# A change to a kernel

A Trainium2 kernel in Tile. Each change is traced through the code before it is run; then its result is given, and at the end why.

## The inputs

From the reference program:

~~~python
kernel_name = 'mk_recurrent_d1_jaxref_r4_5720d6'
~~~

The reference program's inputs, by name, type and shape:

~~~text
L0_attn_x: float32 [2, 2048, 256]
L0_attn_Ws: float32 [16, 256]
L0_attn_bs: float32 [16]
L0_attn_Wi: float32 [16, 256]
L0_attn_bi: float32 [16]
L0_attn_Wo: float32 [256, 16]
L0_attn_bo: float32 [256]
L0_attn_Wg: float32 [256, 256]
L0_attn_bg: float32 [256]
L0_attn_ln_w: float32 [256]
L0_attn_ln_b: float32 [256]
L0_attn_A: float32 [16, 16]
L0_ffn_input_ids: int32 [2, 128]
L0_ffn_gate_w: float32 [16, 256]
L0_ffn_gate_b: float32 [16]
L0_ffn_w13: float32 [16, 256, 256]
L0_ffn_w2: float32 [16, 256, 128]
L0_ffn_w13_s: float32 [256, 256]
L0_ffn_w2_s: float32 [256, 128]
~~~

## The kernel

This version passes the check below.

~~~python
from contextlib import ExitStack
import concourse.bass as bass
import concourse.tile as tile
from concourse import mybir
from concourse.masks import make_identity, make_upper_triangular
from concourse._compat import with_exitstack
F32 = mybir.dt.float32
F16 = mybir.dt.float16
I32 = mybir.dt.int32
U32 = mybir.dt.uint32
AF = mybir.ActivationFunctionType
ALU = mybir.AluOpType
AX = mybir.AxisListType
LN_EPS = 1e-5
TOPK = 4
ROUTE_SCALE = 2.5
WARM = (8, 1)
OTHERS = (1, 1)
KEEP = (0, 8, 8, 0)
PACES = (0.8, 0.6, 0.5)
NPACE = (0.5, 0.9)
FPACE = (0.9, 0.8)
RPACE = (0.8, 0.4)
LATER = 2
SPACE = 0.5
RSQRT_GUESS = 1597463007.0
@with_exitstack
def kernel_body(
    ctx: ExitStack,
    tc: tile.TileContext,
    x: bass.AP,
    WsT: bass.AP,
    bs: bass.AP,
    WiT: bass.AP,
    bi: bass.AP,
    WoT: bass.AP,
    bo: bass.AP,
    WgT: bass.AP,
    bg: bass.AP,
    ln_w: bass.AP,
    ln_b: bass.AP,
    AT: bass.AP,
    gwT: bass.AP,
    gb: bass.AP,
    w13T: bass.AP,
    w2T: bass.AP,
    w13sT: bass.AP,
    w2sT: bass.AP,
    out: bass.AP,
):
    nc = tc.nc
    B, S, D = x.shape
    N = AT.shape[0]
    E = gwT.shape[1]
    I = w2T.shape[1]
    P = 128
    NC = D // P
    NG = 4
    J = B * S // (NG * P)
    L = 32
    LATE = 12
    CH = P * J // L
    T = 2 * P
    STARTS = (0, J, 20, 28)
    JT = [b - a for a, b in zip(STARTS, STARTS[1:] + (NG * J,))]
    RP = [jt * P for jt in JT]
    NT = [jt * TOPK + E for jt in JT]
    MT = [40, 56, 42, 24]
    PARTS = range(len(JT))
    JM, NM = max(JT), max(NT)
    FETCH = (7, 9, 0, 1)
    ONE = N
    assert B == 2 and NC == 2 and I == P and J == 8 and N == 16 and max(RP) <= 4096
    const = ctx.enter_context(tc.tile_pool(name="const", bufs=1))
    keep = ctx.enter_context(tc.tile_pool(name="keep", bufs=4))
    work = ctx.enter_context(tc.tile_pool(name="work", bufs=2))
    small = ctx.enter_context(tc.tile_pool(name="small", bufs=1))
    ps_gu = ctx.enter_context(tc.tile_pool(name="ps_gu", bufs=2, space=bass.MemoryType.PSUM))
    ps_y = ctx.enter_context(tc.tile_pool(name="ps_y", bufs=2, space=bass.MemoryType.PSUM))
    ps_t = ctx.enter_context(tc.tile_pool(name="ps_t", bufs=2, space=bass.MemoryType.PSUM))
    ps_r = ctx.enter_context(tc.tile_pool(name="ps_r", bufs=1, space=bass.MemoryType.PSUM))
    ps_b = ctx.enter_context(tc.tile_pool(name="ps_b", bufs=1, space=bass.MemoryType.PSUM))
    dram = ctx.enter_context(tc.tile_pool(name="dram", bufs=1, space=bass.MemoryType.DRAM))
    ctx.enter_context(tc.manual_schedule())
    def quarter(t, g):
        half = S // 2
        return t[g // 2, (g % 2) * half : (g % 2 + 1) * half, :].rearrange("(p j) d -> p j d", j=J)
    def place(g, j):
        i = g * J + j
        h = max(h for h in PARTS if STARTS[h] <= i)
        return h, i - STARTS[h]
    def within(g, j0, j1):
        while j0 < j1:
            h, at = place(g, j0)
            j2 = min(j1, j0 + JT[h] - at)
            yield h, at, j0, j2
            j0 = j2
    xs, ys, scattered = {}, {}, {}
    for h in PARTS:
        xs[h] = dram.tile([(NT[h] + E) * P, D], F32, tag=f"xs{h}", name=f"xs_{h}")
        ys[h] = dram.tile([NT[h] * P, D], F32, tag=f"ys{h}", name=f"ys_{h}")
        scattered[h] = []
    def pair_of(rows, t):
        return rows.rearrange("(t p) d -> p t d", p=P)[:, t : t + 2, :]
    def one_of(rows, t):
        return rows[t * P : (t + 1) * P, :]
    xn = {}
    def home(shape, name, *keys):
        at = PLACES[keys]
        return keep.tile(shape, F32, tag=f"big{at}", name=name, bufs=1)
    PLACES = {("xn", g): g for g in range(NG)}
    PLACES.update({("xnT", g): NG + g for g in range(NG)})
    PLACES.update({("gate", 0): 2 * NG, ("gate", 1): NG, ("gate", 2): NG + 1, ("gate", 3): NG + 2})
    PLACES.update({("oh", h): 2 * NG + 1 for h in PARTS})
    def load_x(g):
        xn[g] = home([P, J, D], f"xn_{g}", "xn", g)
        for j in range(0, J, 2):
            nc.sync.dma_start(out=xn[g][:, j : j + 2, :], in_=quarter(x, g)[:, j : j + 2, :])
    warm = const.tile([P, 1], F32, name="warm")
    nc.vector.memset(warm, 0.0)
    nc.scalar.activation(warm, warm, AF.Silu)
    load_x(0)
    gw = const.tile([P, NC, E], F32, name="gw")
    nc.scalar.dma_start(out=gw, in_=gwT.rearrange("(c p) e -> p c e", p=P))
    gbb = const.tile([P, E], F32, name="gbb")
    nc.scalar.dma_start(out=gbb, in_=gb.broadcast_to([P, E]))
    lnw = const.tile([P, NC, 1], F32, name="lnw")
    nc.scalar.dma_start(out=lnw, in_=ln_w.rearrange("(c p) o -> p c o", p=P))
    wsw = const.tile([P, NC, N], F32, name="wsw")
    nc.scalar.dma_start(out=wsw, in_=WsT.rearrange("(c p) n -> p c n", p=P))
    wiw = const.tile([P, NC, N], F32, name="wiw")
    nc.scalar.dma_start(out=wiw, in_=WiT.rearrange("(c p) n -> p c n", p=P))
    lnb = const.tile([P, NC, 1], F32, name="lnb")
    nc.scalar.dma_start(out=lnb, in_=ln_b.rearrange("(c p) o -> p c o", p=P))
    wg = const.tile([P, NC, D], F32, name="wg")
    nc.scalar.dma_start(out=wg, in_=WgT.rearrange("(c p) e -> p c e", p=P))
    brow = work.tile([1, D + 2 * N], F32, tag="yt", name="brow")
    nc.scalar.dma_start(out=brow[:, 0:D], in_=bg)
    nc.scalar.dma_start(out=brow[:, D : D + N], in_=bs)
    nc.scalar.dma_start(out=brow[:, D + N : D + 2 * N], in_=bi)
    gin = const.tile([P, NC, E + N], F32, name="gin")
    ident = const.tile([P, P], F32, name="ident")
    make_identity(nc, ident)
    ones = const.tile([P, P], F32, name="ones")
    nc.gpsimd.memset(ones, 1.0)
    iota_e = const.tile([P, E, JM], F16, name="iota_e")
    nc.gpsimd.iota(iota_e, pattern=[[1, E], [0, JM]], base=0, channel_multiplier=0,
                   allow_small_or_imprecise_dtypes=True)
    iota_p = const.tile([P, 1], F32, name="iota_p")
    nc.gpsimd.iota(iota_p, pattern=[[1, 1]], base=0, channel_multiplier=1,
                   allow_small_or_imprecise_dtypes=True)
    before = const.tile([P, P], F32, name="before")
    make_upper_triangular(nc, before, diag=False)
    going = {}
    for n in sorted(set(JT)):
        going[n] = const.tile([P, E, n], F16, name=f"going_{n}")
        nc.gpsimd.memset(going[n], 1.0)
        nc.gpsimd.memset(going[n][:, :, 0:1], 0.0)
    u_tok = const.tile([P, J, NG, 32], F32, name="u_tok")
    nc.gpsimd.memset(u_tok, 0.0)
    nc.gpsimd.memset(u_tok[:, :, :, ONE : ONE + 1], 40.0)
    a_bd = const.tile([P, P], F32, name="a_bd")
    nc.gpsimd.memset(a_bd, 0.0)
    h_in = const.tile([P, CH], F32, name="h_in")
    nc.gpsimd.memset(h_in, 0.0)
    tick = const.tile([1, 1], F32, name="tick")
    bcat = const.tile([P, D + N], F32, name="bcat")
    w13s = const.tile([P, NC, 2 * I], F32, name="w13s")
    w2s = const.tile([P, D], F32, name="w2s")
    w13 = const.tile([P, E, NC, 2 * I], F32, name="w13")
    w2 = const.tile([P, E, D], F32, name="w2")
    wob = const.tile([P, D], F32, name="wob")
    def load_shared():
        nc.sync.dma_start(out=w13s, in_=w13sT.rearrange("(c p) f -> p c f", p=P))
        nc.sync.dma_start(out=w2s, in_=w2sT)
    def load_experts():
        for e in range(0, E, 4):
            for c in range(NC):
                nc.sync.dma_start(
                    out=w13[:, e : e + 4, c, :],
                    in_=w13T[e : e + 4, c * P : (c + 1) * P, :].rearrange("e p f -> p e f"),
                )
            nc.sync.dma_start(
                out=w2[:, e : e + 4, :], in_=w2T[e : e + 4].rearrange("e p f -> p e f")
            )
    def load_others():
        for g in range(NG):
            nc.sync.dma_start(out=a_bd[32 * g : 32 * g + N, 32 * g : 32 * g + N], in_=AT)
            nc.sync.dma_start(out=wob[32 * g : 32 * g + N, :], in_=WoT)
            nc.sync.dma_start(out=wob[32 * g + ONE : 32 * g + ONE + 1, :], in_=bo)
    def input_weights():
        nc.vector.tensor_copy(gin[:, :, 0:E], gw)
        nc.vector.tensor_add(wsw, wsw, wiw)
        for c in range(NC):
            nc.vector.tensor_scalar_mul(gin[:, c, E : E + N], wsw[:, c, :], lnw[:, c, :])
    def weights():
        nc.vector.tensor_add(brow[:, D : D + N], brow[:, D : D + N], brow[:, D + N : D + 2 * N])
        lnb_r = work.tile([P, NC, P], F32, tag="yt", name="lnb_r")
        for c in range(NC):
            nc.scalar.activation(lnb_r[:, c, :], ones, AF.Copy, scale=lnb[:, c, :])
        yield 0.6
        pb = ps_t.tile([P, 512], F32, tag="xt", name="pb")
        for rhs, w, at in ((wg, D, 0), (wsw, N, D)):
            for c in range(NC):
                nc.tensor.matmul(
                    pb[:, at : at + w], lhsT=lnb_r[:, c, :], rhs=rhs[:, c, :],
                    start=(c == 0), stop=False,
                )
            nc.tensor.matmul(
                pb[:, at : at + w], lhsT=ones[0:1, :], rhs=brow[:, at : at + w],
                start=False, stop=True,
            )
        nc.scalar.copy(bcat, pb[:, 0 : D + N])
        for c in range(NC):
            nc.scalar.activation(wg[:, c, :], wg[:, c, :], AF.Copy, scale=lnw[:, c, :])
        yield 1.0
    gate, hhs, sc, rs2, xnT = {}, {}, {}, {}, {}
    def rsqrt(rs, v, h):
        bits = small.tile(list(v.shape), I32, tag="bits", name="bits")
        t = small.tile(list(v.shape), F32, tag="t", name="t")
        nc.vector.tensor_single_scalar(bits, v.bitcast(I32), 1, op=ALU.logical_shift_right)
        nc.vector.tensor_scalar_mul(h, v, -0.5)
        nc.vector.tensor_scalar(rs.bitcast(I32), bits, -1.0, RSQRT_GUESS, ALU.mult, ALU.add)
        for _ in range(3):
            yield 0.5
            nc.vector.tensor_mul(t, rs, rs)
            nc.vector.tensor_mul(t, t, h)
            nc.vector.scalar_tensor_tensor(rs, t, 1.5, rs, ALU.add, ALU.mult)
        yield 0.2
    def norms(segs, hurry=False):
        tiles = [(g, j) for g, j0, j1 in segs for j in range(j0, j1)]
        n, name = len(tiles), "_".join(f"{g}{j0}" for g, j0, _ in segs)
        st = small.tile([P, n, 6], F32, tag="st", name=f"st_{name}")
        mv = small.tile([P, n, 2], F32, tag="mv", name=f"mv_{name}")
        for i, (g, j) in enumerate(tiles):
            nc.vector.bn_stats(st[:, i, :], xn[g][:, j, :])
            nc.vector.bn_aggr(mv[:, i, :], st[:, i, :])
            if i % 2:
                yield 1.1
        v = small.tile([P, 2, n], F32, tag="v", name=f"v_{name}")
        h = small.tile([P, 2, n], F32, tag="h", name=f"h_{name}")
        rs = small.tile([P, 2, n], F32, tag="rs", name=f"rs_{name}", bufs=4)
        i = 0
        for g, j0, j1 in segs:
            rs2[g, j0, j1] = rs[:, 1, i : i + j1 - j0]
            for j in range(j0, j1):
                rs2[g, j] = rs[:, 1, i : i + 1]
                i += 1
        def second():
            nc.vector.reciprocal(v[:, 1, :], v[:, 0, :])
            nc.vector.tensor_mul(v[:, 1, :], v[:, 1, :], mv[:, :, 1])
            nc.vector.tensor_scalar_add(v[:, 1, :], v[:, 1, :], LN_EPS)
        nc.vector.tensor_scalar_add(v[:, 0, :], mv[:, :, 1], LN_EPS)
        if hurry:
            yield from rsqrt(rs[:, 0, :], v[:, 0, :], h[:, 0, :])
        else:
            second()
            yield from rsqrt(rs, v, h)
            shift = small.tile([P, n], F32, tag="shift", name=f"shift_{name}")
            nc.vector.scalar_tensor_tensor(
                shift, mv[:, :, 0], -1.0, rs[:, 0, :], ALU.mult, ALU.mult
            )
        for i, (g, j) in enumerate(tiles):
            if hurry or i % 2:
                nc.vector.tensor_scalar(
                    xn[g][:, j, :], xn[g][:, j, :], mv[:, i, 0:1], rs[:, 0, i : i + 1],
                    ALU.subtract, ALU.mult,
                )
            else:
                nc.scalar.activation(
                    xn[g][:, j, :], xn[g][:, j, :], AF.Identity,
                    bias=shift[:, i : i + 1], scale=rs[:, 0, i : i + 1],
                )
            if i % 2:
                yield 0.7
        if hurry:
            input_weights()
            second()
            yield from rsqrt(rs[:, 1, :], v[:, 1, :], h[:, 1, :])
    def turn_x(g, jj):
        pt = ps_t.tile([P, NC, T], F32, tag="xt", name=f"pt_{g}_{jj}")
        for c in range(NC):
            for b in range(2):
                nc.tensor.transpose(
                    pt[:, c, b * P : (b + 1) * P], xn[g][:, jj + b, c * P : (c + 1) * P], ident
                )
        nc.scalar.copy(xnT[g][:, jj // 2], pt)
    def scores_of(h, at, n):
        if h not in sc:
            sc[h] = small.tile([P, JT[h], E], F32, tag=f"sc{h}", name=f"sc_{h}")
        return sc[h][:, at : at + n, :]
    inputs_of, fronted = {}, set()
    def front(g, j0=0, j1=J):
        pg = ps_b.tile([P, J, E + N], F32, tag="tab", name=f"pg_{g}_{j0}")
        if g not in xnT:
            xnT[g] = home([P, J // 2, NC, T], f"xnT_{g}", "xnT", g)
        turn_x(g, j0)
        yield 0.5
        if g == 0:
            for jj in range(j0, j1, 2):
                if jj + 2 < j1:
                    turn_x(g, jj + 2)
                    yield 0.5
                for b in range(2):
                    for c in range(NC):
                        nc.tensor.matmul(
                            pg[:, jj + b, :], lhsT=xnT[g][:, jj // 2, c, b * P : (b + 1) * P],
                            rhs=gin[:, c, :], start=(c == 0), stop=(c == NC - 1),
                        )
                yield 0.4
            got = pg.rearrange("p (q b) n -> p q b n", b=2)
        else:
            for jj in range(j0 + 2, j1, 2):
                turn_x(g, jj)
                yield 0.5
            W = E + N
            up = pg.rearrange("p j n -> p (j n)")
            for c in range(NC):
                for q in range(J // 2):
                    nc.tensor.matmul(
                        up[q * W : (q + 1) * W, :], lhsT=gin[:, c, :], rhs=xnT[g][:, q, c, :],
                        start=(c == 0), stop=(c == NC - 1),
                    )
            sT = work.tile([P, 2, P], F32, tag="hh", name=f"sT_{g}")
            nc.scalar.copy(sT, up.rearrange("p (b t) -> p b t", b=2))
            yield 1.0
            ps = ps_t.tile([P, 2, J // 2, W], F32, tag="xt", name=f"ps_{g}")
            for b in range(2):
                nc.tensor.transpose(ps[:, b].rearrange("p q n -> p (q n)"), sT[:, b, :], ident)
            got = ps.rearrange("p b q n -> p q b n")
        for h, at, a, b in within(g, j0, j1):
            nc.scalar.activation(
                scores_of(h, at, b - a).rearrange("p (q b) n -> p q b n", b=2),
                got[:, a // 2 : b // 2, :, 0:E], AF.Tanh, scale=0.5,
            )
        if g == 0:
            us = small.tile([P, J, N], F32, tag="us", name="us")
            nc.scalar.copy(us.rearrange("p (q b) n -> p q b n", b=2), got[:, :, :, E : E + N])
            inputs_of[0] = us.rearrange("p (q b) n -> p q b n", b=2)
        else:
            inputs_of[g] = got[:, :, :, E : E + N]
            inputs(g)
        fronted.add(g)
        yield 0.6
    def inputs(g):
        u = u_tok[:, :, g, 0:N]
        nc.vector.tensor_mul(
            u.rearrange("p (q b) n -> p q b n", b=2), inputs_of[g],
            rs2[g, 0, J].rearrange("p (q b) -> p q b", b=2).unsqueeze(3).broadcast_to([P, J // 2, 2, N]),
        )
        nc.vector.tensor_add(
            u, u, bcat[:, D : D + N].unsqueeze(1).broadcast_to([P, J, N])
        )
    def project(g, early=False, j0=0, j1=J):
        if g not in gate:
            gate[g] = home([P, J, D], f"gate_{g}", "gate", g)
            hhs[g] = keep.tile([P, J * P], F32, tag="hhs", name=f"hhs_{g}")
        xT = {j: xnT[g][:, j // 2] for j in range(j0, j1, 2)}
        for j in range(j0, j1, 2):
            for b in range(2):
                pc = ps_y.tile([P, 512], F32, tag="y", name=f"pc_{g}_{j}_{b}")
                for c in range(NC):
                    nc.tensor.matmul(
                        pc[:, 0:D], lhsT=xT[j][:, c, b * P : (b + 1) * P], rhs=wg[:, c, :],
                        start=(c == 0), stop=(c == NC - 1),
                    )
                if early:
                    nc.scalar.copy(gate[g][:, j + b, :], pc[:, 0:D])
                yield 0.9
                if not early:
                    biased(g, j + b, pc[:, 0:D])
            hh = hhs[g][:, j * P : (j + 2) * P]
            for i in range(2):
                gu = ps_gu.tile([P, 512], F32, tag="gu", name=f"gus_{g}_{j}_{i}")
                for c in range(NC):
                    nc.tensor.matmul(
                        gu[:, 0:T], lhsT=w13s[:, c, i * I : (i + 1) * I], rhs=xT[j][:, c, :],
                        start=(c == 0), stop=(c == NC - 1),
                    )
                if i == 0:
                    nc.scalar.activation(hh, gu[:, 0:T], AF.Silu)
                yield 0.9
            nc.vector.tensor_mul(hh, gu[:, 0:T], hh)
            if not early:
                opened(g, j)
            yield 0.8
    def biased(g, j, v):
        nc.vector.scalar_tensor_tensor(
            gate[g][:, j, :], v, rs2[g, j], bcat[:, 0:D], ALU.mult, ALU.add
        )
    def opened(g, j):
        nc.scalar.activation(
            gate[g][:, j : j + 2, :], gate[g][:, j : j + 2, :], AF.Tanh, scale=0.5
        )
    def late(g, j0, j1):
        for j in range(j0, j1, 2):
            for b in range(2):
                biased(g, j + b, gate[g][:, j + b, :])
            opened(g, j)
            yield 1.0
    wk, texp, rows_at, i8 = {}, {}, {}, {}
    odd = const.tile([1, len(JT) + 1], F32, name="odd")
    routed, placed = set(), set()
    iota_e1 = const.tile([P, E], F32, name="iota_e1")
    nc.gpsimd.iota(iota_e1, pattern=[[1, E]], base=0, channel_multiplier=0,
                   allow_small_or_imprecise_dtypes=True)
    own = const.tile([P, E], F32, name="own")
    nc.gpsimd.memset(own, 1.0)
    nc.gpsimd.affine_select(own, own, pattern=[[-P // E, E]], compare_op=ALU.is_ge, fill=0.0,
                            base=0, channel_multiplier=1)
    nc.gpsimd.affine_select(own, own, pattern=[[P // E, E]], compare_op=ALU.is_ge, fill=0.0,
                            base=P // E - 1, channel_multiplier=-1)
    eighth = {}
    for h in PARTS:
        eighth[h] = const.tile([P, 2], F32, name=f"eighth_{h}")
        nc.gpsimd.iota(eighth[h], pattern=[[1, 2]], base=NT[h] * P // 8, channel_multiplier=2,
                       allow_small_or_imprecise_dtypes=True)
    def apart(ins, group):
        tc.declare_no_dep(ins, group=group, reason="rows differ")
        tc.add_to_no_dep_group(group, ins)
        nc.gpsimd.memset(tick, 0.0)
    def fill_first():
        source = u_tok.rearrange("p j g n -> p (j g n)")
        n = source.shape[1] // D
        fill_rows(xs[0], 0, NT[0], source, n)
    def fill_rows(rows, t0, t1, source, n):
        for t in range(t0, t1, 2 * n):
            nc.sync.dma_start(
                out=rows[t * P : (t + 2 * n) * P, :].rearrange("(q p t) d -> p q (t d)", p=P, t=n),
                in_=source.unsqueeze(1).broadcast_to([P, 2, n * D]),
            )
    def fill_behind(h):
        fill_rows(xs[h], TOPK * JT[h], NT[h], xn[0].rearrange("p j d -> p (j d)"), J)
    def fill_results(h):
        for t in range(MT[h], NT[h], 2):
            nc.sync.dma_start(out=pair_of(ys[h], t), in_=xn[0][:, 0:2, :])
    def fill(h, at8):
        for i in range(2):
            ins = nc.gpsimd.indirect_dma_start(
                out=xs[h].rearrange("(r e) d -> r (e d)", e=8), in_offset=None,
                out_offset=bass.IndirectOffsetOnAxis(ap=at8[:, i : i + 1], axis=0),
                in_=xn[0].rearrange("p j d -> p (j d)"),
            )
            apart(ins.ins, f"fill{h}")
    def best(g):
        for h, at, a, b in within(g, 0, J):
            n = b - a
            s = sc[h][:, at : at + n, :]
            if h not in i8:
                i8[h] = small.tile([P, JT[h], 8], U32, tag=f"i8{h}", name=f"i8_{h}")
            nc.vector.tensor_scalar(s, s, 0.5, 0.5, ALU.mult, ALU.add)
            bia = small.tile([P, J, E], F32, tag="bia", name=f"bia_{g}_{a}")
            m8 = small.tile([P, J, 8], F32, tag="m8", name=f"m8_{g}_{a}")
            nc.vector.tensor_add(bia[:, 0:n], s, gbb.unsqueeze(1).broadcast_to([P, n, E]))
            yield 0.4
            for j in range(0, n, 4):
                for jj in range(j, min(j + 4, n)):
                    nc.vector.max(m8[:, jj, :], bia[:, jj, :])
                for jj in range(j, min(j + 4, n)):
                    nc.vector.max_index(i8[h][:, at + jj, :], m8[:, jj, :], bia[:, jj, :])
                yield 1.0
    sums_of = {}
    def route(h, whole=True):
        s, jt, ntile = sc[h], JT[h], NT[h]
        f8 = small.tile([P, TOPK, jt], F16, tag="f8", name=f"f8_{h}")
        nc.vector.tensor_copy(f8, i8[h][:, :, 0:TOPK].rearrange("p j k -> p k j"))
        both = home([P, (TOPK * 3 + 3) * E * jt // 2], f"oh_{h}", "oh", h)
        tmp = both[:, 0 : TOPK * E * jt].rearrange("p (k e j) -> p k e j", k=TOPK, e=E)
        halves = both[:, TOPK * E * jt :].bitcast(F16).rearrange("p (k e j) -> p k e j", k=TOPK + 3, e=E)
        oh, half, mask = halves[:, 0:TOPK], halves[:, TOPK : TOPK + 2], halves[:, TOPK + 2]
        nc.vector.tensor_tensor(
            oh, f8.unsqueeze(2).broadcast_to([P, TOPK, E, jt]),
            iota_e[:, :, 0:jt].unsqueeze(1).broadcast_to([P, TOPK, E, jt]), ALU.is_equal,
        )
        yield 0.05 * jt
        nc.vector.tensor_add(half, oh[:, 0:2], oh[:, 2:4])
        nc.vector.tensor_add(mask, half[:, 0], half[:, 1])
        yield 0.05 * jt
        rows = small.tile([P, E], F32, tag="rows", name=f"rows_{h}")
        nc.vector.tensor_reduce(rows, mask, AX.X, ALU.add)
        pr = ps_t.tile([P, 512], F32, tag="xt", name=f"pr_{h}")
        nc.tensor.matmul(pr[:, 0:E], lhsT=before, rhs=rows, start=True, stop=True)
        nc.tensor.matmul(pr[:, E : 2 * E], lhsT=ones, rhs=rows, start=True, stop=True)
        pos = small.tile([P, E, jt], F32, tag="r1", name=f"pos_{h}")
        nc.vector.tensor_tensor_scan(
            pos.rearrange("p e j -> p (e j)"), going[jt].rearrange("p e j -> p (e j)"),
            mask.rearrange("p e j -> p (e j)"), 0.0, ALU.mult, ALU.add,
        )
        ci = small.tile([P, E], I32, tag="ci", name=f"ci_{h}")
        nc.vector.tensor_scalar_add(ci, pr[:, E : 2 * E], float(P - 1))
        nc.vector.tensor_single_scalar(ci, ci, P.bit_length() - 1, op=ALU.logical_shift_right)
        nt = small.tile([P, E], F32, tag="nt", name=f"nt_{h}")
        nc.vector.tensor_copy(nt, ci)
        end = small.tile([P, 1, E], F32, tag="end", name=f"end_{h}")
        nc.vector.tensor_tensor_scan(end[:, 0, :], ones[:, 0:E], nt, 0.0, ALU.mult, ALU.add)
        off = small.tile([P, E, 1], F32, tag="off", name=f"off_{h}")
        nc.vector.tensor_sub(off[:, :, 0], end[:, 0, :], nt)
        nc.vector.scalar_tensor_tensor(
            off[:, :, 0], off[:, :, 0], float(P), pr[:, 0:E], ALU.mult, ALU.add
        )
        nc.vector.scalar_tensor_tensor(
            pos, pos, -1.0, off.broadcast_to([P, E, jt]), ALU.add, ALU.add
        )
        yield 2.0
        tl = small.tile([P, E], F32, tag="tl", name=f"tl_{h}")
        nc.vector.scalar_tensor_tensor(
            tl, end[:, 0, :], -float(ntile + 1), iota_e1, ALU.add, ALU.subtract
        )
        nc.vector.scalar_tensor_tensor(tl, nt, 0.0, tl, ALU.is_gt, ALU.mult)
        nc.vector.tensor_mul(tl, tl, own)
        ll = small.tile([P, 1], F32, tag="ll", name=f"ll_{h}")
        nc.vector.tensor_reduce(ll, tl, AX.X, ALU.add)
        at8 = keep.tile([P, 2], I32, tag="at8", name=f"at8_{h}", bufs=3)
        nc.vector.scalar_tensor_tensor(
            at8, ll.broadcast_to([P, 2]), float(P // 8), eighth[h], ALU.mult, ALU.add
        )
        if h:
            fill(h, at8)
            send_rest(h - 1)
        nc.vector.tensor_mul(tmp, oh, pos.unsqueeze(1).broadcast_to([P, TOPK, E, jt]))
        yield 0.07 * jt
        sf = small.tile([P, jt * TOPK], F32, tag="sf", name=f"sf_{h}")
        nc.vector.tensor_reduce(
            sf.rearrange("p (j k) -> p j k", k=TOPK), tmp.rearrange("p k e j -> p j k e"),
            AX.X, ALU.add,
        )
        rows_at[h] = keep.tile([P, jt * TOPK], I32, tag="rows_at", name=f"rows_at_{h}", bufs=4)
        nc.vector.tensor_copy(rows_at[h], sf)
        placed.add(h)
        yield 0.1 * jt
        te = small.tile([P, E], F32, tag="te", name=f"te_{h}")
        nc.vector.tensor_tensor(te, iota_p.broadcast_to([P, E]), end[:, 0, :], ALU.is_ge)
        tf = small.tile([P, 1], F32, tag="tf", name=f"tf_{h}")
        nc.vector.tensor_reduce(tf, te, AX.X, ALU.add)
        pe = ps_t.tile([P, 512], F32, tag="xt", name=f"pe_{h}")
        nc.tensor.matmul(pe[0:1, 0:ntile], lhsT=tf, rhs=ident[:, 0:ntile], start=True, stop=True)
        texp[h] = keep.tile([1, ntile], I32, tag="texp", name=f"texp_{h}", bufs=4)
        nc.vector.tensor_scalar_min(texp[h], pe[0:1, 0:ntile], float(E - 1))
        nc.vector.tensor_scalar(
            odd[:, h : h + 1], end[0:1, 0, E - 1 : E], -float(MT[h]), 0.0, ALU.add, ALU.max
        )
        yield 1.0
        routed.add(h)
        sums_of[h] = tmp, oh
        if whole:
            yield from shares(h)
    def shares(h):
        s, jt, (tmp, oh) = sc[h], JT[h], sums_of[h]
        wk[h] = keep.tile([P, jt, TOPK], F32, tag=f"wk{h}", name=f"wk_{h}", bufs=1)
        turned = small.tile([P, E, jt], F32, tag="r1", name=f"turned_{h}")
        nc.scalar.copy(turned, s.rearrange("p j e -> p e j"))
        nc.vector.tensor_mul(tmp, oh, turned.unsqueeze(1).broadcast_to([P, TOPK, E, jt]))
        yield 0.07 * jt
        nc.vector.tensor_reduce(wk[h], tmp.rearrange("p k e j -> p j k e"), AX.X, ALU.add)
        den = small.tile([P, jt], F32, tag="den", name=f"den_{h}")
        nc.vector.tensor_reduce(den, wk[h], AX.X, ALU.add)
        nc.vector.reciprocal(den, den)
        nc.vector.tensor_scalar_mul(den, den, ROUTE_SCALE)
        nc.vector.tensor_mul(wk[h], wk[h], den.unsqueeze(2).broadcast_to([P, jt, TOPK]))
        yield 0.07 * jt + 0.4
    U = u_tok.rearrange("p j g n -> p j (g n)")
    H = const.tile([P, J, P], F32, name="H")
    end1 = const.tile([P, CH], F32, name="end1")
    miss = const.tile([P, 1], F32, name="miss")
    odd_sum = const.tile([1, 1], F32, name="odd_sum")
    n_odd = const.tile([1, 1], I32, name="n_odd")
    per = P // CH
    def at(t, s):
        return t[:, s % J, s // J :: per]
    def run(first):
        for s in range(LATE if first else 0, L):
            if first and s == LATE:
                nc.scalar.activation(at(H, s), at(U, s), AF.Tanh)
                yield 1.0
                continue
            pr = ps_r.tile([P, CH], F32, tag="rec", name="pr")
            nc.tensor.matmul(
                pr, lhsT=a_bd, rhs=(h_in if s == 0 else at(H, s - 1)), start=True, stop=True
            )
            hs = small.tile([P, CH], F32, tag="hs", name="hs", bufs=2)
            nc.vector.tensor_add(hs, pr, at(U, s))
            nc.scalar.activation(at(H, s), hs, AF.Tanh)
            yield 1.0
    def hand_on():
        end = at(H, L - 1)
        nc.vector.tensor_copy(h_in[:, 1:CH], end[:, 0 : CH - 1])
        for g in (1, 3):
            nc.vector.tensor_copy(
                h_in[32 * g : 32 * (g + 1), 0:1], end[32 * (g - 1) : 32 * g, CH - 1 : CH]
            )
    def recurrence():
        for jj in range(0, J, 4):
            pu = ps_t.tile([P, 512], F32, tag="xt", name=f"pu_{jj}")
            for j in range(jj, jj + 4):
                nc.tensor.transpose(pu[:, (j - jj) * P : (j - jj + 1) * P], U[:, j, :], ident)
            nc.vector.tensor_copy(U[:, jj : jj + 4, :], pu.rearrange("p (j t) -> p j t", j=4))
            yield 1.0
        yield from run(True)
        hand_on()
        nc.vector.tensor_copy(end1, at(H, L - 1))
        yield 1.0
        yield from run(False)
        ne = small.tile([P, CH], F32, tag="ne", name="ne")
        nc.vector.tensor_tensor(ne, end1, at(H, L - 1), ALU.not_equal)
        nc.vector.tensor_reduce(miss, ne, AX.X, ALU.add)
        pn = ps_r.tile([P, CH], F32, tag="rec", name="pn")
        nc.tensor.matmul(pn[0:1, 0:1], lhsT=miss, rhs=ones[:, 0:1], start=True, stop=True)
        nc.vector.tensor_copy(odd[:, len(JT) :], pn[0:1, 0:1])
        yield 1.0
    PE = [mybir.EngineType.PE]
    AHEAD = 8
    pairs = [(h, t) for h in PARTS for t in range(0, MT[h], 2)]
    eid, xrow, xT, gus, hid, yrow = {}, {}, {}, {}, {}, {}
    ACT, DVE = [mybir.EngineType.Activation], [mybir.EngineType.DVE]
    def experts_of(numbers, engines=PE):
        _, got = nc.values_load_multi_w_load_instructions(
            numbers, engines=engines, min_val=0, max_val=E - 1,
            skip_runtime_bounds_check_because="a sum of comparisons, at most E - 1",
        )
        return got if isinstance(got, (list, tuple)) else [got]
    left = {}
    def send(h):
        left[h] = [(i, k) for i in range(JT[h]) for k in range(TOPK)]
        send_rest(h, KEEP[h])
    def send_rest(h, n=0):
        while len(left[h]) > n:
            i, k = left[h].pop(0)
            g, j = divmod(STARTS[h] + i, J)
            ins = nc.gpsimd.indirect_dma_start(
                out=xs[h], in_=xn[g][:, j, :], in_offset=None,
                out_offset=bass.IndirectOffsetOnAxis(
                    ap=rows_at[h][:, TOPK * i + k : TOPK * i + k + 1], axis=0
                ),
            )
            scattered[h].append(ins.ins)
            apart(ins.ins, f"scatter{h}")
    def fetch(h, i, k, rows):
        nc.gpsimd.indirect_dma_start(
            out=rows, out_offset=None, in_=ys[h],
            in_offset=bass.IndirectOffsetOnAxis(
                ap=rows_at[h][:, TOPK * i + k : TOPK * i + k + 1], axis=0
            ),
        )
    def after_all_sent(ins, h):
        for sins in scattered[h]:
            tc.add_manual_dep(
                ins.ins, sins.name,
                mybir.DependencyInfo(mybir.DependencyClass.Sync, mybir.DependencyReason.DATA),
                reason="all rows of the part are in their slots",
            )
    def load_pair(n):
        h, t = pairs[n]
        xrow[n] = work.tile([P, 2, D], F32, tag="xrow", name=f"xrow_{n}", bufs=3)
        ins = nc.sync.dma_start(
            out=xrow[n].rearrange("p i d -> p (i d)"), in_=pair_of(xs[h], t)
        )
        after_all_sent(ins, h)
    def store_pair(n):
        h, t = pairs[n]
        nc.sync.dma_start(
            out=pair_of(ys[h], t), in_=yrow[n].rearrange("p i d -> p (i d)")
        )
    def turn_in(n):
        pt = ps_t.tile([P, NC, 2, P], F32, tag="xt", name=f"xt_{n}")
        for c in range(NC):
            for i in range(2):
                nc.tensor.transpose(pt[:, c, i, :], xrow[n][:, i, c * P : (c + 1) * P], ident)
        xT[n] = work.tile([P, NC, 2, P], F32, tag="xT", name=f"xT_{n}")
        nc.scalar.copy(xT[n], pt)
    w1, of_copy = {}, {}
    def weights_a(n):
        weights_of(n, 0)
    def weights_b(n):
        weights_of(n, 1)
    def weights_of(n, i):
        h, t = pairs[n]
        if t % AHEAD == 0:
            m = min(AHEAD, MT[h] - t)
            got = experts_of(texp[h][0:1, t + i : t + m : 2], DVE if i and h < LATER else ACT)
            for j, e in enumerate(got):
                of_copy[h, t + 2 * j + i] = e
        w1[n, i] = work.tile([P, NC, 2 * I], F32, tag="w1", name=f"w1_{n}_{i}", bufs=3)
        own = w13[:, bass.ds(of_copy[h, t + i], 1), :, :].rearrange("p e c f -> p (e c f)")
        to = w1[n, i].rearrange("p c f -> p (c f)")
        if i and h < LATER:
            nc.vector.tensor_copy(to, own)
        else:
            nc.scalar.copy(to, own)
    def first(n):
        gus[n] = ps_gu.tile([P, 2, 2, P], F32, tag="gu", name=f"gu_{n}")
        first_of(n, 0)
    def first_of(n, i):
        for f in range(2):
            for c in range(NC):
                nc.tensor.matmul(
                    gus[n][:, f, i, :], lhsT=w1[n, i][:, c, f * I : (f + 1) * I],
                    rhs=xT[n][:, c, i, :], start=(c == 0), stop=(c == NC - 1),
                )
    def first_too(n):
        first_of(n, 1)
        hid[n] = work.tile([P, 2, P], F32, tag="hh", name=f"hh_{n}")
        nc.scalar.activation(hid[n], gus[n][:, 0], AF.Silu)
    def times(n):
        nc.vector.tensor_mul(hid[n], gus[n][:, 1], hid[n])
    def second(n):
        h, t = pairs[n]
        if t % AHEAD == 0:
            m = min(AHEAD, MT[h] - t)
            for i, e in enumerate(experts_of(texp[h][0:1, t : t + m])):
                eid[h, t + i] = e
        y = ps_y.tile([P, 2, D], F32, tag="y", name=f"y_{n}")
        for i in range(2):
            nc.tensor.matmul(
                y[:, i, :], lhsT=hid[n][:, i, :], rhs=w2[:, bass.ds(eid[h, t + i], 1), :],
                start=True, stop=True,
            )
        yrow[n] = work.tile([P, 2, D], F32, tag="yrow", name=f"yrow_{n}")
        nc.scalar.copy(yrow[n], y)
    def rest(h):
        for t in range(MT[h], NT[h]):
            e = experts_of(texp[h][0:1, t : t + 1])[0]
            xr = small.tile([P, D], F32, tag="r1", name=f"r_row_{h}_{t}")
            after_all_sent(nc.sync.dma_start(out=xr, in_=one_of(xs[h], t)), h)
            pt = ps_r.tile([P, NC, P], F32, tag="rec", name=f"r_xt_{h}_{t}")
            for c in range(NC):
                nc.tensor.transpose(pt[:, c, :], xr[:, c * P : (c + 1) * P], ident)
            xt = small.tile([P, NC, P], F32, tag="r2", name=f"r_t_{h}_{t}")
            nc.scalar.copy(xt, pt)
            gu = ps_r.tile([P, 2 * I], F32, tag="rec", name=f"r_gu_{h}_{t}")
            for c in range(NC):
                nc.tensor.matmul(
                    gu, lhsT=xt[:, c, :], rhs=w13[:, bass.ds(e, 1), c, :],
                    start=(c == 0), stop=(c == NC - 1),
                )
            hh = small.tile([P, D], F32, tag="r1", name=f"r_hh_{h}_{t}")
            nc.scalar.activation(hh[:, 0:I], gu[:, 0:I], AF.Silu)
            nc.vector.tensor_mul(hh[:, 0:I], gu[:, I : 2 * I], hh[:, 0:I])
            ph = ps_r.tile([P, P], F32, tag="rec", name=f"r_ph_{h}_{t}")
            nc.tensor.transpose(ph, hh[:, 0:I], ident)
            hT = small.tile([P, NC, P], F32, tag="r2", name=f"r_hT_{h}_{t}")
            nc.vector.tensor_copy(hT[:, 0, :], ph)
            y = ps_r.tile([P, D], F32, tag="rec", name=f"r_y_{h}_{t}")
            nc.tensor.matmul(
                y, lhsT=hT[:, 0, :], rhs=w2[:, bass.ds(e, 1), :], start=True, stop=True
            )
            yr = small.tile([P, D], F32, tag="r1", name=f"r_yr_{h}_{t}")
            nc.vector.tensor_copy(yr, y)
            nc.sync.dma_start(out=one_of(ys[h], t), in_=yr)
    def exceptions():
        nc.vector.tensor_reduce(odd_sum, odd, AX.X, ALU.add)
        nc.vector.tensor_copy(n_odd, odd_sum)
        yield 0.5
        r = nc.values_load(
            n_odd[0:1, 0:1], min_val=0, max_val=P * CH + sum(NT),
            skip_runtime_bounds_check_because="comparisons and tiles beyond the usual number",
        )
        with tc.If(r > 0):
            with tc.For_i(0, 2 * CH, 1):
                hand_on()
                all_of(run(False))
            for h in PARTS:
                rest(h)
        yield 1.0
    def gated(*gs):
        for j in range(0, J, 2):
            po = {
                g: (ps_b if g == gs[0] else ps_r).tile(
                    [P, 2, D], F32, tag="tab" if g == gs[0] else "rec", name=f"po_{g}_{j}"
                ) for g in gs
            }
            for b in range(2):
                for g in gs:
                    nc.tensor.matmul(
                        po[g][:, b, :], lhsT=H[32 * g : 32 * g + ONE + 1, j + b, :],
                        rhs=wob[32 * g : 32 * g + ONE + 1, :], start=True, stop=True,
                    )
            yield 0.9
            for g in gs:
                o = gate[g][:, j : j + 2, :]
                nc.vector.scalar_tensor_tensor(o, o, 1.0, po[g], ALU.add, ALU.mult)
                yield 0.6
                nc.vector.scalar_tensor_tensor(o, o, 0.5, xn[g][:, j : j + 2, :], ALU.mult, ALU.add)
                yield 0.6
    def tiles_of(h):
        return [divmod(i, J) for i in range(STARTS[h], STARTS[h] + JT[h], 2)]
    fetched = {}
    n_fetched = [0]
    def fetch_rows(h, n):
        at = FETCH[n_fetched[0] % len(FETCH)]
        n_fetched[0] += 1
        fetched[h, n] = keep.tile([P, 2, TOPK, D], F32, tag=f"big{at}", name=f"y4_{h}_{n}", bufs=1)
        for b in range(2):
            for k in range(TOPK):
                fetch(h, 2 * n + b, k, fetched[h, n][:, b, k, :])
    def finish(h):
        tiles = tiles_of(h)
        xr, yt = {}, {}
        DEPTH = len(FETCH)
        def load(n):
            if n < len(tiles):
                fetch_rows(h, n)
        def load_x2(n):
            g, j = tiles[n]
            xr[n] = work.tile([P, 2, D], F32, tag="xr", name=f"xr_{g}_{j}", bufs=3)
            nc.sync.dma_start(out=xr[n], in_=quarter(x, g)[:, j : j + 2, :])
        def last(n):
            g, j = tiles[n]
            nc.vector.tensor_mul(yt[n], gate[g][:, j : j + 2, :], yt[n])
            nc.vector.tensor_add(xr[n], yt[n], xr[n])
            nc.sync.dma_start(out=quarter(out, g)[:, j : j + 2, :], in_=xr[n])
        for n in range(2):
            load_x2(n)
        for n in range(DEPTH):
            load(n)
        yield 0.1
        for n, (g, j) in enumerate(tiles):
            yt[n] = work.tile([P, 2, D], F32, tag="yt", name=f"yt_{g}_{j}")
            py = ps_y.tile([P, 2, D], F32, tag="y", name=f"ysh_{g}_{j}")
            for b in range(2):
                nc.tensor.matmul(
                    py[:, b, :], lhsT=hhs[g][:, (j + b) * P : (j + b + 1) * P], rhs=w2s,
                    start=True, stop=True,
                )
            yield 0.9
            for b in range(2):
                for k in range(TOPK):
                    nc.vector.scalar_tensor_tensor(
                        yt[n][:, b, :], fetched[h, n][:, b, k, :], wk[h][:, 2 * n + b, k : k + 1],
                        py[:, b, :] if k == 0 else yt[n][:, b, :], ALU.mult, ALU.add,
                    )
                    if k % 2:
                        yield 1.0
            nc.scalar.activation(yt[n], yt[n], AF.Silu)
            yield 0.4
            load(n + DEPTH)
            if n > 0:
                last(n - 1)
                if n + 1 < len(tiles):
                    load_x2(n + 1)
            yield 1.2
        last(len(tiles) - 1)
        yield 1.2
    def chain(*parts):
        for part in parts:
            yield from part
    def in_turn(*parts):
        parts = list(parts)
        while parts:
            for part in list(parts):
                got = next(part, None)
                if got is None:
                    parts.remove(part)
                else:
                    yield got
    def all_of(part):
        for _ in part:
            pass
    LEAD = 2
    LAG = 3
    load_shared()
    load_x(1)
    fill_first()
    load_x(2)
    load_x(3)
    load_others()
    all_of(norms([(0, 0, J)], True))
    load_experts()
    fill_behind(1)
    def busy(n):
        pw = ps_gu.tile([P, 512], F32, tag="gu", name="pw")
        for _ in range(n):
            nc.tensor.matmul(
                pw, lhsT=ident, rhs=u_tok[:, 0:4, :, :].rearrange("p j g n -> p (j g n)"),
                start=True, stop=True,
            )
    busy(WARM[0])
    all_of(front(0))
    begin = weights()
    next(begin)
    early = project(0, True)
    for n, _ in enumerate(chain(best(0), route(0, False))):
        if n == 0:
            all_of(begin)
            busy(WARM[1])
        if n > 5:
            next(early, None)
    send(0)
    def when_fronted(g):
        while g not in fronted:
            yield None
    others = chain(early, when_fronted(1), project(1, True))
    for n, _ in enumerate(chain(
        norms([(1, 0, J), (2, 0, J)]), shares(0), front(1), front(2), best(1), best(2), route(1, False),
    )):
        for _ in range(OTHERS[n > 20]):
            next(others, None)
    send(1)
    starts = [sum(MT[:h]) // 2 for h in PARTS]
    now = [0]
    done = {""}
    def mark(name):
        done.add(name)
        return
        yield
    def after(name, slot=0):
        while name not in done or now[0] < slot:
            yield None
    class Lane:
        def __init__(self, *parts):
            self.part, self.pace, self.credit, self.over = chain(*parts), 1.0, 0.0, False
        def gap(self):
            self.credit = min(self.credit + self.pace, 2.5)
            while self.credit > 0 and not self.over:
                got = next(self.part, "over")
                if got == "over":
                    self.over = True
                elif got is None:
                    break
                elif isinstance(got, tuple):
                    self.pace = got[0]
                else:
                    self.credit -= got
    def pace(v):
        yield (v,)
    def inputs_0():
        inputs(0)
        yield 0.5
    def rest_of(part):
        for got in part:
            yield got and 0.9
    def behind(h):
        fill_behind(h)
        return
        yield
    def results(h):
        fill_results(h)
        return
        yield
    def sending(h):
        send(h)
        return
        yield
    norming = Lane(pace(NPACE[0]), norms([(3, 0, J)]), mark("n3"))
    fronting = Lane(pace(FPACE[0]), after("n3"), front(3), mark("f3"))
    routing = Lane(
        pace(RPACE[0]), shares(1), inputs_0(), after("f3"), best(3), mark("u"), behind(2), route(2), sending(2),
        behind(3), route(3), sending(3), mark("2"), late(0, 0, J), late(1, 0, J), mark("l0"),
    )
    filling = Lane(
        pace(PACES[0]), rest_of(others), mark("p1"), project(2), after("f3"), project(3), mark("p3"),
    )
    closing = Lane(
        pace(PACES[1]), after("p1"), after("rec"), after("l0"),
        *(results(h) for h in PARTS), exceptions(), gated(0, 1), pace(PACES[2]), finish(0), after("p3"), pace(PACES[1]), gated(2, 3), mark("gated"), pace(PACES[2]),
        after("", starts[2] + LAG + 1), finish(1), after("", starts[3] + LAG + 1), finish(2), mark("end"),
    )
    stepping = Lane(pace(SPACE), after("u"), recurrence(), mark("rec"))
    lanes = [norming, fronting, routing, filling, closing, stepping]
    def gaps(n):
        for _ in range(n):
            for lane in lanes:
                lane.gap()
    for n in range(len(pairs) + LAG):
        now[0] = n
        while n + LEAD < len(pairs) and not scattered[pairs[n + LEAD][0]]:
            routing.gap()
        if 0 <= n - LAG:
            store_pair(n - LAG)
        for m in range(0 if n == 0 else n + LEAD, min(n + LEAD + 1, len(pairs))):
            load_pair(m)
        for stages in (
            ((turn_in, 0), (times, 2), (weights_a, 0)), ((first, 1),), ((weights_b, 0), (first_too, 1)), ((second, 2),)
        ):
            for stage, lag in stages:
                if 0 <= n - lag < len(pairs):
                    stage(n - lag)
            gaps(1)
    while not closing.over:
        now[0] += 1
        gaps(1)
    all_of(finish(len(JT) - 1))
_OUTS = [((2, 2048, 256), "float32")]
def kernel(**inputs):
    import numpy as _np
    import concourse.bacc as _bacc
    import concourse.tile as _tile
    from concourse import mybir as _mybir
    from concourse.bass_utils import run_bass_kernel_spmd as _run
    def arr(name):
        return _np.asarray(inputs[name])
    laid = {
        "x": arr("L0_attn_x"),
        "WsT": arr("L0_attn_Ws").T,
        "bs": arr("L0_attn_bs")[None, :],
        "WiT": arr("L0_attn_Wi").T,
        "bi": arr("L0_attn_bi")[None, :],
        "WoT": arr("L0_attn_Wo").T,
        "bo": arr("L0_attn_bo")[None, :],
        "WgT": arr("L0_attn_Wg").T,
        "bg": arr("L0_attn_bg")[None, :],
        "ln_w": arr("L0_attn_ln_w")[:, None],
        "ln_b": arr("L0_attn_ln_b")[:, None],
        "AT": arr("L0_attn_A").T,
        "gwT": arr("L0_ffn_gate_w").T,
        "gb": arr("L0_ffn_gate_b")[None, :],
        "w13T": arr("L0_ffn_w13").transpose(0, 2, 1),
        "w2T": arr("L0_ffn_w2").transpose(0, 2, 1),
        "w13sT": arr("L0_ffn_w13_s").T,
        "w2sT": arr("L0_ffn_w2_s").T,
    }
    nc = _bacc.Bacc("TRN2", target_bir_lowering=False, num_devices=1)
    arrays, args = {}, []
    for name, v in laid.items():
        a = _np.ascontiguousarray(v)
        arrays[f"in_{name}_dram"] = a
        args.append(nc.dram_tensor(f"in_{name}_dram", a.shape, _mybir.dt.from_np(a.dtype), kind="ExternalInput").ap())
    for i, (shape, dtype) in enumerate(_OUTS):
        dt = _mybir.dt.from_np(_np.dtype(dtype))
        args.append(nc.dram_tensor(f"out_{i}_dram", shape, dt, kind="ExternalOutput").ap())
    with _tile.TileContext(nc) as tc:
        kernel_body(tc, *args)
    r = _run(nc, [arrays], core_ids=[0])
    got = tuple(r.results[0][f"out_{i}_dram"] for i in range(len(_OUTS)))
    return got[0]
~~~

## The check

Each version is built for the chip and then run in the instruction-level simulator with its race detector on. The run must end, and the outputs must be finite and agree with the reference within bounds. A version can fail by a data race, a semaphore race, a deadlock, NaN or inf, wrong values, a read of memory that it has not written, or a refusal by the build. The simulator fills memory that was never written with NaN and refuses most reads of bytes that still belong to an earlier tile. Tile gives a tile its slot at its first write; tiles of one tag take their slots in the order in which the code first writes them, while other ready work may be reordered; a deadlock over slots is found when the kernel is built.

## Change 1, to the kernel above

~~~diff
--- before.py
+++ after.py
@@ -21,7 +21,7 @@
 NPACE = (0.5, 0.9)
 FPACE = (0.9, 0.8)
 RPACE = (0.8, 0.4)
-LATER = 2
+BY_DVE = (0, 1, 1, 0)
 SPACE = 0.5
 RSQRT_GUESS = 1597463007.0
 @with_exitstack
@@ -68,7 +68,7 @@
     MT = [40, 56, 42, 24]
     PARTS = range(len(JT))
     JM, NM = max(JT), max(NT)
-    FETCH = (7, 9, 0, 1)
+    FETCH = (9, 0, 1)
     ONE = N
     assert B == 2 and NC == 2 and I == P and J == 8 and N == 16 and max(RP) <= 4096
     const = ctx.enter_context(tc.tile_pool(name="const", bufs=1))
@@ -478,6 +478,8 @@
         yield 0.05 * jt
         rows = small.tile([P, E], F32, tag="rows", name=f"rows_{h}")
         nc.vector.tensor_reduce(rows, mask, AX.X, ALU.add)
+        if h > 1:
+            yield 0.1
         pr = ps_t.tile([P, 512], F32, tag="xt", name=f"pr_{h}")
         nc.tensor.matmul(pr[:, 0:E], lhsT=before, rhs=rows, start=True, stop=True)
         nc.tensor.matmul(pr[:, E : 2 * E], lhsT=ones, rhs=rows, start=True, stop=True)
@@ -532,6 +534,8 @@
         nc.vector.tensor_tensor(te, iota_p.broadcast_to([P, E]), end[:, 0, :], ALU.is_ge)
         tf = small.tile([P, 1], F32, tag="tf", name=f"tf_{h}")
         nc.vector.tensor_reduce(tf, te, AX.X, ALU.add)
+        if h > 1:
+            yield 0.1
         pe = ps_t.tile([P, 512], F32, tag="xt", name=f"pe_{h}")
         nc.tensor.matmul(pe[0:1, 0:ntile], lhsT=tf, rhs=ident[:, 0:ntile], start=True, stop=True)
         texp[h] = keep.tile([1, ntile], I32, tag="texp", name=f"texp_{h}", bufs=4)
@@ -590,7 +594,9 @@
             )
     def recurrence():
         for jj in range(0, J, 4):
-            pu = ps_t.tile([P, 512], F32, tag="xt", name=f"pu_{jj}")
+            pu = (ps_b if jj else ps_r).tile(
+                [P, 512], F32, tag="tab" if jj else "rec", name=f"pu_{jj}"
+            )
             for j in range(jj, jj + 4):
                 nc.tensor.transpose(pu[:, (j - jj) * P : (j - jj + 1) * P], U[:, j, :], ident)
             nc.vector.tensor_copy(U[:, jj : jj + 4, :], pu.rearrange("p (j t) -> p j t", j=4))
@@ -676,13 +682,13 @@
         h, t = pairs[n]
         if t % AHEAD == 0:
             m = min(AHEAD, MT[h] - t)
-            got = experts_of(texp[h][0:1, t + i : t + m : 2], DVE if i and h < LATER else ACT)
+            got = experts_of(texp[h][0:1, t + i : t + m : 2], DVE if i and BY_DVE[h] else ACT)
             for j, e in enumerate(got):
                 of_copy[h, t + 2 * j + i] = e
         w1[n, i] = work.tile([P, NC, 2 * I], F32, tag="w1", name=f"w1_{n}_{i}", bufs=3)
         own = w13[:, bass.ds(of_copy[h, t + i], 1), :, :].rearrange("p e c f -> p (e c f)")
         to = w1[n, i].rearrange("p c f -> p (c f)")
-        if i and h < LATER:
+        if i and BY_DVE[h]:
             nc.vector.tensor_copy(to, own)
         else:
             nc.scalar.copy(to, own)
@@ -761,8 +767,8 @@
             for h in PARTS:
                 rest(h)
         yield 1.0
-    def gated(*gs):
-        for j in range(0, J, 2):
+    def gated(*gs, j0=0, j1=J):
+        for j in range(j0, j1, 2):
             po = {
                 g: (ps_b if g == gs[0] else ps_r).tile(
                     [P, 2, D], F32, tag="tab" if g == gs[0] else "rec", name=f"po_{g}_{j}"
@@ -888,7 +894,7 @@
     def when_fronted(g):
         while g not in fronted:
             yield None
-    others = chain(early, when_fronted(1), project(1, True))
+    others = chain(early, when_fronted(1), project(1, True), when_fronted(2), project(2, True))
     for n, _ in enumerate(chain(
         norms([(1, 0, J), (2, 0, J)]), shares(0), front(1), front(2), best(1), best(2), route(1, False),
     )):
@@ -944,14 +950,14 @@
     fronting = Lane(pace(FPACE[0]), after("n3"), front(3), mark("f3"))
     routing = Lane(
         pace(RPACE[0]), shares(1), inputs_0(), after("f3"), best(3), mark("u"), behind(2), route(2), sending(2),
-        behind(3), route(3), sending(3), mark("2"), late(0, 0, J), late(1, 0, J), mark("l0"),
+        behind(3), route(3), sending(3), mark("2"), late(0, 0, J), late(1, 0, J), late(2, 0, J), mark("l0"),
     )
     filling = Lane(
-        pace(PACES[0]), rest_of(others), mark("p1"), project(2), after("f3"), project(3), mark("p3"),
+        pace(PACES[0]), rest_of(others), mark("p1"), after("f3"), project(3, False, 0, 4), mark("p3"),
     )
     closing = Lane(
         pace(PACES[1]), after("p1"), after("rec"), after("l0"),
-        *(results(h) for h in PARTS), exceptions(), gated(0, 1), pace(PACES[2]), finish(0), after("p3"), pace(PACES[1]), gated(2, 3), mark("gated"), pace(PACES[2]),
+        *(results(h) for h in PARTS), exceptions(), gated(0, 1), pace(PACES[2]), finish(0), after("p3"), pace(PACES[1]), gated(2, 3, j1=4), gated(2, j0=4), mark("gated"), pace(PACES[2]),
         after("", starts[2] + LAG + 1), finish(1), after("", starts[3] + LAG + 1), finish(2), mark("end"),
     )
     stepping = Lane(pace(SPACE), after("u"), recurrence(), mark("rec"))
@@ -978,7 +984,7 @@
     while not closing.over:
         now[0] += 1
         gaps(1)
-    all_of(finish(len(JT) - 1))
+    all_of(chain(project(3, False, 4, J), gated(3, j0=4), finish(len(JT) - 1)))
 _OUTS = [((2, 2048, 256), "float32")]
 def kernel(**inputs):
     import numpy as _np
~~~

### Trace

1. The hunks, in order.
- `LATER` becomes `BY_DVE = (0, 1, 1, 0)`: the engine of the second weight copy, per part.
- `FETCH` becomes (9, 0, 1): keep tags big9, big0, big1; `DEPTH` is 3.
- Two `yield 0.1` in `route` for h = 2, 3, ahead of `pr` and `pe` (tag "xt").
- `pu_0` moves to ps_r "rec", `pu_4` to ps_b "tab"; each [128, 512] fp32, bufs 1.
- `weights_of`: register load and copy both follow `BY_DVE[h]`.
- `gated` gains `j0`, `j1`.
- `others` gains `when_fronted(2), project(2, True)`.
- `routing` gains `late(2, 0, J)`; `filling` drops `project(2)` and projects g = 3 for j 0..3 only.
- `closing`: `gated(2, 3, j1=4), gated(2, j0=4)`.
- Tail: `project(3, False, 4, J), gated(3, j0=4), finish(3)`.

2. `BY_DVE`. Both uses carry the test `i and BY_DVE[h]`. For h = 0, i = 1 the registers load on ACT and `nc.scalar.copy` uses them; for h = 1, 2 they load on DVE and `nc.vector.tensor_copy` uses them. Both operands are SBUF fp32. No use of `LATER` remains.

3. The new yields. Is a PSUM tile held across them? `pr` and `pe` are created after the yield and written at once; `pr` is last read by the `off` update before `yield 2.0`, `pe` by `tensor_scalar_min` before `yield 1.0`. What newly crosses a yield is `rows` and `tf`, small tags used only by `route`; routes 2 and 3 run in turn in one lane. `0.1` is neither None nor a tuple, so `Lane.gap` subtracts it as credit.

4. `pu`. A 512 fp32 row is 2 KiB, one bank, the padded size of both tags ("rec" already holds `r_xt` [P, 2, P] and `po` [P, 2, 256]). PSUM stays 2+2+2+1+1 = 8 banks. jj = 0: four transposes and the copy to `U[:, 0:4, :]` precede the yield; `run` takes "rec" later in the same lane. jj = 4: the previous "tab" tile is `pg_3_0`, last read by `nc.scalar.copy(sT, ...)` inside `front(3)`. `stepping` starts after "u", which follows "f3", so that reader is already traced. The next "tab" tile is in `gated(0, 1)`, after "rec". No cycle forms.

5. Parts and coverage. STARTS (0, 8, 20, 28), JT (8, 12, 8, 4). Part 0 is g0; part 1 is g1 and g2 j 0..3; part 2 is g2 j 4..7 and g3 j 0..3; part 3 is g3 j 4..7.
- gate[2]: raw copy in `project(2, True)`, bias and tanh in `late(2, 0, 8)`, `gated` at j = 0, 2 then j = 4, 6.
- gate[3]: j = 0, 2 in `filling` and `gated(2, 3, j1=4)`; j = 4, 6 in the tail, reusing `gate[3]` and `hhs[3]` through `if g not in gate`.
`finish(2)` reads (2,4), (2,6), (3,0), (3,2), all gated before it; `finish(3)` reads (3,4), (3,6), gated just ahead of it. A single-g `gated` uses only "tab", written and read per trip. Every row is covered once.

6. Does `late(2)` read gate[2] before `project(2, True)` writes it? No mark orders `routing` against `filling` here, so steps are counted. Each j pair of `project` yields 5 times, 20 per group.
- First loop: `best(0)` 3 yields, `route(0, False)` 6, so n = 0..8, and `early` advances 3 times.
- Second loop: norms 8+4+8 = 20, shares 2, fronts 6+6, best(1) 3, best(2) 4, route 6: 47 trips. `early` uses 17 (n = 0..16); `fronted` gains 1 at n = 27; `project(1)` takes n = 27..46, exactly 20.
- All 20 steps of `project(2)` fall to `filling`: pace 0.8, cost 0.9, about 23 gaps. The last gate copy is at step 17.
- `routing` must pass "f3": `norms(3)` costs 2×... 4×1.1 + 1.7 + 4×0.7 = 8.9 at pace 0.5, about 17 gaps; `front(3)` 3.6 at 0.9, about 4 more. Then best(3), two routes with shares and late(0), late(1) (8.0) at pace 0.8, over 25 gaps.
The extra `routing.gap()` calls in the `while` come only when a part is unsent at n + 2 = 20, 48, 69, by which time 72 gaps have run. `late(2)` therefore comes well after gap 23.

7. Slot homes, all bufs 1. xn g in big0..3, xnT g in big4..7, gate 0..3 in big8, big4, big5, big6, oh in big9. gate[2] takes big5 from xnT[1]; its first write follows `project(1)` in the same chain. gate[3] takes big6 from xnT[2]; `project(3)` follows "p1", which now includes `project(2)`. xnT[3] in big7 is now read in the tail, and 7 has left `FETCH`, so nothing claims big7 early.

8. The fetch rotation. `finish(0)`, 4 tiles: big9, big0, big1, big9. `finish(1)`, 6 tiles: 0, 1, 9, 0, 1, 9. `finish(2)`: 0, 1, 9, 0. `finish(3)`: 1, 9. Within a finish, `load(n + 3)` is traced after the readers of tile n, and its slot is that of tile n. The first claims now come in the prologue of `finish(0)`:
- big9: last holder oh_3, read by `shares(3)` inside `route(3)`, before "l0".
- big0: xn[0], read by `fill`, `fill_behind`, `send_rest(0)`, `fill_results` and `gated(0, 1)`. All lie ahead of the main loop, in `routing` before "l0" or in `closing` before `finish(0)`.
- big1: xn[1], newly claimed in the prologue. Its scatters: `send(1)` keeps 8, flushed by `send_rest(h - 1)` in `route(2)`; `send(2)` keeps 8, flushed in `route(3)`. `gated(0, 1)` is its last reader, traced earlier.
No reader is traced after the new tile's first write.

9. Does `finish(0)` fetch from `ys[0]` before part 0 is stored? The last part 0 pair, n = 19, is stored at n = 22, gap 88. `recurrence` starts after "u" (gap 21 or later) and costs 2 + 20 + 1 + 32 + 1 = 56 at pace 0.5, about 110 gaps. "rec" falls past gap 130. Parts 1 and 2 keep their `after("", starts + LAG + 1)` gates; part 3 is fetched after the main loop.

10. PSUM "y" and "gu" in `project`, bufs 2. In early mode `pc` is read before its yield. `gu` for i = 1 is held across one yield, and `gus[n]` lives from `first(n)` to `times(n)`, whose read comes in the first stage group of the next iteration. With two slots a third tile waits on a reader traced later only if three are open. `filling` runs at most one step per gap in steady state; its i = 0 tile is freed by the Silu at once. Sequence with `gus[m]` open: gu0 written, freed; gu1 takes that slot; its multiply arrives within two gaps. `first(m+1)` needs the slot that `times(m)` has just freed. At most two are open. In the tail `project(3)` runs alone, each `pc` read by `biased` before the next-but-one.

11. `exceptions()` may rewrite `H` under the `If`; every `gated`, the tail's included, is traced after it. `rs2[3, j]` sits in tag "rs", bufs 4, three tiles, still live in the tail. No SBUF tag grows.

12. Weighing. No certain fault was found. The riskiest new access is the prologue write of `y4_0_2` into big1, closed by `gated(0, 1)` standing before `finish(0)` and by `send_rest(h - 1)` in `route(2)`. Next is `late(2)`, closed by the count in step 6. The residual risk is a slot cycle from the shifted interleaving. The forecast is a pass.

Verdict before the run: it passes the check (chance of passing: 77 in 100).

### Result

The version passed the check.

## Why change 1 passed

A near version deadlocked:

~~~text
DeadlockException: Deadlock detected!
Tile y4_0_0_4491 (needed by I-4494, InstDMACopy from kernel.py::644) is waiting for a slot of tag 'big7' of pool 'keep' (bufs=1); all of that tag's slots are held by xnT_3_1392.
If the tiles on a line above must be live at the same time, raise bufs= for their tag or give some of them another tag.
  line 1026, in kernel: with _tile.TileContext(nc) as tc:
~~~

From that version to this one:

~~~diff
--- before.py
+++ after.py
@@ -69,5 +69,5 @@
     PARTS = range(len(JT))
     JM, NM = max(JT), max(NT)
-    FETCH = (7, 9, 0, 1)
+    FETCH = (9, 0, 1)
     ONE = N
     assert B == 2 and NC == 2 and I == P and J == 8 and N == 16 and max(RP) <= 4096
~~~

The tightest place is tag big7. `PLACES` puts xnT[3] in big7, `bufs=1`. The change moves half of the reads that `project(3)` makes of it to the last line, `project(3, False, 4, J)`, traced after every step of `closing`. So xnT[3] holds the only big7 slot through `finish(0)`, `finish(1)` and `finish(2)`. `FETCH = (9, 0, 1)` keeps every `y4` tile off that tag. The earlier holders of big9, big0 and big1 (oh_3, xn[0], xn[1]) have all their readers traced before `finish(0)`.

The near version kept 7 first in `FETCH`, so `fetch_rows(0, 0)` asked for big7. Its message says so: y4_0_0_4491 waits for 'big7', held by xnT_3_1392. The message does not name the way back. Likely `yt_0_0` waits on that fetch and DVE's later work, `times(n)` included, is written after it under `manual_schedule()`, so PE stops at a `second(n)` that reads `hid[n]`. The tail's `pc` matmuls on xnT[3] then never run. In the original kernel all of `project(3)` stood in `filling`, so big7 was free by then.

The rule comes from the code and the message: a `bufs=1` slot frees only after its holder's last reader. That deadlock arose in the build, so no program existed. This version on a chip: not run.

The trace in hindsight. Step 7 decided it: "7 has left `FETCH`".

False steps:
- Step 6, "about 4 more": `fronting` holds 2.5 credit, so "f3" falls at gap 19, two after "n3" at 17.
- Step 9, "gap 21 or later" and "past gap 130": "u" is gap 20 and "rec" gap 128, still after 88.
- Steps 8 and 12, big1 "newly claimed": the original, with `DEPTH` 4, also claimed big1 in that prologue.
- Steps 8 and 12, the 8 scatters kept by `send(1)` as readers of xn[1]: they are i = 10, 11 and read xn[2]. The 8 kept by `send(2)`, also listed under big1 in step 8, are i = 6, 7 of part 2 and read xn[3].

The pass settles the slot-cycle doubt of step 12 and the `late(2)` order for this build.

To carry over. When a change moves a tile's last reader later, here xnT[3] into the tail, list every other tile that uses the same `bufs=1` tag, rotation tables such as `FETCH` included. Check that none is first written before that reader.
